# A change to a kernel

A Trainium2 kernel in raw Bass. Each change is traced through the code before it is run; then its result is given, and at the end why.

## The inputs

From the reference program:

~~~python
kernel_name = 'mk_flamingo_gated_d1_seqx_r8_bae4a1'
~~~

The reference program's inputs, by name, type and shape:

~~~text
x: float32 [8, 128, 256]
ctx_2048: float32 [8, 128, 256]
g_xattn: float32 [1]
g_ffn: float32 [1]
L0_xattn_ssm_kernel: float32 [16, 256]
L0_xattn_D: float32 [16]
L0_ffn_w_gate: float32 [1024, 256]
L0_ffn_w_up: float32 [1024, 256]
L0_ffn_w_down: float32 [256, 1024]
~~~

## The kernel

This version passes the check below.

~~~python
from contextlib import ExitStack
import concourse.bass as bass
from concourse import mybir
ALU = mybir.AluOpType
ACT = mybir.ActivationFunctionType
F32 = mybir.dt.float32
BF16 = mybir.dt.bfloat16
AX_X = mybir.AxisListType.X
LN_EPS = 1e-5
Q_EPS = 1e-5
ROUND = 12582912.0
P = 128
HD = 8
HB = HD // 2
PAIRS = 3 * HB * HB
GH = 4
def gated_block(nc, x, ctx_in, g_xattn, g_ffn, filt, D, w_gate, w_up, w_down, out):
    B, S, L = x.shape
    H = filt.shape[0]
    F = w_gate.shape[0]
    NH = 2
    BH = B // NH
    NP = B // 2
    LB = L // P
    KT = L // P
    FT = F // P
    NG = H // GH
    ROWS = LB * BH
    SLOTS = HD
    ACC = SLOTS // 4
    FW = 512
    NF = F // FW
    assert S == P and L == 2 * P and B == 8 and H * HD == P and F == 2 * FW
    with ExitStack() as ctx:
        def sb(name, shape, dt=F32):
            return ctx.enter_context(nc.sbuf_tensor(name, shape, dt))
        def ps(name, shape):
            return ctx.enter_context(nc.psum_tensor(name, shape, F32))
        def sem(name):
            return ctx.enter_context(nc.semaphore(name))
        x_sb = sb("x_sb", [P, B, L])
        ident = sb("ident", [P, P])
        flip = sb("flip", [P, P])
        identb = sb("identb", [P, P], BF16)
        skip = sb("skip", [H, 1])
        toep = sb("toep", [P, H, L])
        kT = sb("kT", [P, NH, NG, ROWS, GH, HD])
        qT = sb("qT", [P, NH, ROWS, H, HD])
        kk = sb("kk", [P, NH, NG, ROWS, GH, PAIRS])
        prod = sb("prod", [P, NH, SLOTS, ROWS, P])
        late = prod[:, 1].rearrange("p s r n -> p (s r n)")
        WN = F * L // P
        xn = late[:, WN:2 * WN].rearrange("p (b l) -> p b l", b=B)
        ctx_sb = sb("ctx_sb", [P, B, L])
        wint = [kT[:, 0].rearrange("p g r h i -> p (g r h i)").bitcast(BF16), sb("wint1", [P, WN], BF16)[:],
                sb("wint2", [P, WN], BF16)[:]]
        wgT = sb("wgT", [P, KT, F], BF16)
        wuT = sb("wuT", [P, KT, F], BF16)
        wdT = sb("wdT", [P, FT, L], BF16)
        x1 = ctx_sb
        ones = sb("ones", [P, P])
        free = kk[:, 0].rearrange("p g r h c -> p (g r h c)")
        ln2 = free[:, 0:B * L].rearrange("p (b l) -> p b l", b=B)
        xq = free[:, B * L:B * L * 3 // 2].bitcast(BF16).rearrange("p (b l) -> p b l", b=B)
        xqT = free[:, B * L * 3 // 2:2 * B * L].bitcast(BF16).rearrange("p (b k t) -> p b k t", b=B, k=KT)
        sig = sb("sig", [P, 2, FW])
        ffn = sb("ffn", [P, 2 * WN])
        hid = [ffn[:, 0:F], ffn[:, F:2 * F], free[:, 2 * B * L:2 * B * L + F], free[:, 2 * B * L + F:2 * B * L + 2 * F]]
        hq = ffn[:, 2 * F:3 * F].bitcast(BF16).rearrange("p (n f) -> p n f", n=2)
        hqT = ffn[:, 3 * F:4 * F].bitcast(BF16).rearrange("p (n f t) -> p n f t", n=2, t=P)
        wraw = [late[:, 0:WN], ffn[:, 0:WN], ffn[:, WN:2 * WN]]
        sigf = sig[:].rearrange("p n c -> p (n c)")
        filt_sb = sigf[0:H, 0:L]
        taps = sigf[0:H, L:2 * L + P]
        junk = sigf.bitcast(BF16)
        y_sb = x_sb
        gains = sb("gains", [P, 2])
        tg = sb("tg", [P, 2])
        warm = sb("warm", [P, 1])
        stats = sb("stats", [P, B, 6])
        mv = sb("mv", [P, B, 2])
        rstd = sb("rstd", [P, B])
        veps = sb("veps", [P, B])
        neghalf = sb("neghalf", [P, B])
        stats2 = sb("stats2", [P, B, 6])
        mv2 = sb("mv2", [P, B, 2])
        rstd2 = sb("rstd2", [P, B])
        veps2 = sb("veps2", [P, B])
        negmean = sb("negmean", [P, BH])
        wabs = sb("wabs", [P, 3])
        wscale = sb("wscale", [P, 3])
        winv = sb("winv", [P, 3])
        dscale = sb("dscale", [P, 1])
        roundc = sb("roundc", [P, 1])
        unround = sb("unround", [P, 1])
        amax = sb("amax", [P, B])
        xs = sb("xs", [P, B])
        xinv = sb("xinv", [P, B])
        xrec = sb("xrec", [P, B])
        gs = sb("gs", [P, B])
        us = sb("us", [P, B])
        hm = sb("hm", [P, B])
        hs = sb("hs", [P, B])
        xam = sb("xam", [P, B])
        hrec = sb("hrec", [P, B])
        hinv = sb("hinv", [P, B])
        os_ = sb("os_", [P, B])
        taps_dram = nc.dram_tensor("taps_dram", (H, P + L), F32, kind="Internal").ap()
        conv = ps("conv", [P, 3, 512])
        gate = ps("gate", [P, 512])
        up = ps("up", [P, 2, 512])
        tr = ps("tr", [P, 512])
        acc = ps("acc", [P, 512])
        early = [gate[:], up[:, 0, :], up[:, 1, :], acc[:]]
        trb = tr[:].bitcast(BF16)
        turned = [b.bitcast(BF16) for b in early[0:3]]
        s_ctx = [sem(f"ctx_loaded{i}") for i in range(NH)]
        s_x = [sem(f"x_loaded{i}") for i in range(NH)]
        s_taps = sem("taps_loaded")
        s_skip = sem("skip_loaded")
        s_tapsz = sem("taps_cleared")
        s_tapsd = sem("taps_added")
        s_tapsw = sem("taps_written")
        s_toep = [sem(f"toep_loaded{i}") for i in range(NG)]
        s_g = sem("gains_loaded")
        s_w = [sem(f"w_loaded{i}") for i in range(3)]
        s_const = sem("constants_set")
        s_ident = sem("ident_set")
        s_tg = sem("tanh_done")
        s_st = sem("ln1_stats")
        s_mv = sem("ln1_meanvar")
        s_rs = sem("ln1_rstd")
        s_vp = sem("ln1_veps")
        s_xn = sem("ln1_done")
        s_early = sem("early_transposed")
        s_earlyc = sem("early_copied")
        s_kk0 = sem("first_pairs_formed")
        s_kk = sem("pairs_formed")
        s_conv = sem("head_convolved")
        s_prod = sem("head_products")
        s_add1 = sem("addends_halved_once")
        s_add = sem("addends_halved")
        s_wabs = sem("w_abs_summed")
        s_wsum = sem("w_abs_total")
        s_wsc = sem("w_scales")
        s_dsc = sem("down_scale")
        s_wround = sem("w_rounded")
        s_wT = sem("w_turned")
        s_wTc = sem("w_turned_copied")
        s_wint = sem("w_integers")
        s_mix = sem("pair_mixed")
        s_x1 = sem("residual_done")
        s_mv2 = sem("ln2_meanvar")
        s_ln2 = sem("x_scale_chain")
        s_gs = sem("gate_scale_done")
        s_nm = sem("negated_mean")
        s_center = sem("x1_centred")
        s_xinv = sem("x_inverse_scale")
        s_lnr = sem("x_rounded")
        s_vp2 = sem("ln2_veps")
        s_rs2 = sem("ln2_rstd")
        s_xq = sem("x_quantised")
        s_xqp = sem("xq_transposed")
        s_xqT = sem("xq_copied")
        s_gate = sem("gate_done")
        s_up = sem("up_done")
        s_sig = sem("sigmoid_done")
        s_hid = sem("hidden_done")
        s_hch = sem("hidden_scale_chain")
        s_os = sem("out_scale_done")
        s_hr = sem("hidden_rounded")
        s_hq = sem("hidden_quantised")
        s_hp = sem("hidden_transposed")
        s_hT = sem("hidden_copied")
        s_y = sem("ffn_done")
        s_fin = sem("final_done")
        s_out = sem("out_stored")
        block = ctx.enter_context(nc.Block())
        WSUM_AT = {0: 6, 1: 9, 2: 14}
        TURN_W_AT = {0: -1, 1: 1, 2: 5}
        MIX_AT = 4
        XQ_AT = 9
        GU_AT = {0: 10, 1: 12, 2: 14}
        @block.sync
        def _(sp):
            def load_half(dst, src, s, done):
                sp.dma_start(dst[:, s * BH:(s + 1) * BH, :],
                             src[s * BH:(s + 1) * BH].rearrange("b p l -> p b l")).then_inc(done, 16)
            sp.dma_start(filt_sb, filt).then_inc(s_taps, 16)
            load_half(ctx_sb, ctx_in, 0, s_ctx[0])
            load_half(x_sb, x, 0, s_x[0])
            sp.wait_ge(s_tapsd, 2)
            sp.dma_start(taps_dram, taps).then_inc(s_tapsw, 16)
            load_half(ctx_sb, ctx_in, 1, s_ctx[1])
            sp.wait_ge(s_tapsw, 16)
            def load_toep(g):
                sp.dma_start(toep[:, g * GH:(g + 1) * GH], bass.AP(
                    taps_dram.tensor, g * GH * (P + L), [[1, P], [P + L, GH], [1, L]])).then_inc(s_toep[g], 16)
            def load_weight(i, w):
                sp.dma_start(wraw[i].rearrange("p (t d) -> p t d", d=w.shape[1]),
                             w.rearrange("(t p) d -> p t d", p=P)).then_inc(s_w[i], 16)
            load_toep(0)
            load_half(x_sb, x, 1, s_x[1])
            load_toep(1)
            load_weight(0, w_gate)
            load_toep(2)
            load_weight(1, w_up)
            load_toep(3)
            load_weight(2, w_down)
            for t in range(B):
                sp.wait_ge(s_fin, t + 1)
                sp.dma_start(out[t], y_sb[:, t, :]).then_inc(s_out, 16)
            sp.wait_ge(s_out, 16 * B)
        def hidden_bank(t):
            return (tr[:] if t < BH or t % 2 == 0 else conv[:, 0, :]).bitcast(BF16)
        def out_bank(t):
            return (acc[:] if t < BH or t % 2 == 0 else conv[:, 1, :])[:, 0:L]
        def gate_bank(n):
            return gate[:] if n < NF * BH or n % 2 == 0 else conv[:, 2, :]
        def mix_bank(p):
            return (acc[:], tr[:], conv[:, 0, :], conv[:, 1, :])[p]
        def form_pairs(eng, s, g):
            kg = kT[:, s, g].rearrange("p r h i -> p (r h) i")
            og = kk[:, s, g].rearrange("p r h c -> p (r h) c")
            n = ROWS * GH
            for blk, i0, j0 in ((0, 0, 0), (1, HB, HB), (2, 0, HB)):
                o = og[:, :, blk * HB * HB:(blk + 1) * HB * HB].rearrange("p n (i j) -> p n i j", i=HB)
                a = kg[:, :, i0:i0 + HB].unsqueeze(3).to_broadcast([P, n, HB, HB])
                b = kg[:, :, j0:j0 + HB].unsqueeze(2).to_broadcast([P, n, HB, HB])
                last = eng.tensor_tensor(o, a, b, ALU.mult)
            return last
        @block.gpsimd
        def _(pool):
            pool.dma_start(skip[:], D.unsqueeze(1)).then_inc(s_skip, 16)
            nc.gpsimd.memset(ident[:], 0.0).then_inc(s_const, 1)
            nc.gpsimd.memset(identb[:], 0.0).then_inc(s_const, 1)
            nc.gpsimd.memset(flip[:], 0.0).then_inc(s_const, 1)
            pool.wait_ge(s_const, 3)
            nc.gpsimd.affine_select(out=ident[:], in_=ident[:], compare_op=ALU.not_equal, fill=1.0,
                                    base=0, pattern=[[-1, P]], channel_multiplier=1).then_inc(s_ident, 1)
            nc.gpsimd.affine_select(out=identb[:], in_=identb[:], compare_op=ALU.not_equal, fill=1.0,
                                    base=0, pattern=[[-1, P]], channel_multiplier=1).then_inc(s_ident, 1)
            nc.gpsimd.affine_select(out=flip[:], in_=flip[:], compare_op=ALU.not_equal, fill=1.0,
                                    base=1 - P, pattern=[[1, P]], channel_multiplier=1).then_inc(s_ident, 1)
            pool.dma_start(gains[:, 0:1], g_xattn.unsqueeze(0).to_broadcast([P, 1])).then_inc(s_g, 16)
            pool.dma_start(gains[:, 1:2], g_ffn.unsqueeze(0).to_broadcast([P, 1])).then_inc(s_g, 16)
            nc.gpsimd.memset(neghalf[:], -0.5).then_inc(s_const, 1)
            nc.gpsimd.memset(ones[:], 1.0).then_inc(s_const, 1)
            pool.wait_ge(s_const, 5)
            def rstd_of_half(s):
                pool.wait_ge(s_vp, s + 1)
                half = slice(s * BH, (s + 1) * BH)
                nc.gpsimd.tensor_tensor(rstd[:, half], veps[:, half], neghalf[:, half], ALU.pow).then_inc(s_rs, 1)
            def pairs(s, g):
                form_pairs(nc.gpsimd, s, g).then_inc(s_kk, 1)
            halved = [0]
            def halve(s, h0, n=GH):
                pool.wait_ge(s_prod, s * H + h0 + n)
                c = slice(h0 * HD, (h0 + n) * HD)
                lo = prod[:, s, 0:4, :, c].rearrange("p s r (h a j) -> p (s r) h a j", a=2, j=HB)
                hi = prod[:, s, 4:8, :, c].rearrange("p s r (h a j) -> p (s r) h a j", a=2, j=HB)
                for a in range(2):
                    nc.gpsimd.tensor_tensor(lo[:, :, :, a], lo[:, :, :, a], hi[:, :, :, 1 - a], ALU.add).then_inc(s_add1, 1)
                halved[0] += 1
                pool.wait_ge(s_add1, 2 * halved[0])
                nc.gpsimd.tensor_tensor(prod[:, s, 0:2, :, c], prod[:, s, 0:2, :, c], prod[:, s, 2:4, :, c],
                                        ALU.add).then_inc(s_add, 1)
            def rstd_of(n, b0, nb):
                pool.wait_ge(s_vp2, n + 1)
                nc.gpsimd.tensor_tensor(rstd2[:, b0:b0 + nb], veps2[:, b0:b0 + nb], neghalf[:, 0:nb],
                                        ALU.pow).then_inc(s_rs2, 1)
            def integers(t):
                pool.wait_ge(s_hr, t + 1)
                if t >= 2:
                    pool.wait_ge(s_hp, t - 1)
                nc.gpsimd.tensor_scalar(hq[:, t % 2, :], hid[t % 4], -ROUND, 1.0, ALU.add,
                                        ALU.mult).then_inc(s_hq, 1)
            rstd_of_half(0)
            pool.wait_ge(s_earlyc, 2)
            pairs(0, 1)
            pairs(0, 3)
            rstd_of_half(1)
            pool.wait_ge(s_earlyc, 4)
            pairs(1, 0)
            halve(0, 0)
            pairs(1, 1)
            halve(0, 4)
            halve(0, 8)
            halve(0, 12, 2)
            halve(0, 14, 2)
            pairs(1, 2)
            pairs(1, 3)
            rstd_of(0, 0, 4)
            halve(1, 0)
            halve(1, 4)
            integers(0)
            halve(1, 8)
            integers(1)
            halve(1, 12, 2)
            halve(1, 14, 2)
            integers(2)
            integers(3)
            rstd_of(1, 4, 2)
            rstd_of(2, 6, 2)
            for t in range(BH, B):
                integers(t)
        @block.scalar
        def _(act):
            def copy_k(n, s, lb):
                act.wait_ge(s_early, n + 1)
                nc.scalar.copy(kT[:, s, :, lb * BH:(lb + 1) * BH].rearrange("p g b h i -> p b g (h i)"),
                               early[n % 4].rearrange("p (b g c) -> p b g c", b=BH, g=NG)).then_inc(s_earlyc, 1)
            def copy_q(n, s, lb):
                act.wait_ge(s_early, n + 1)
                nc.scalar.copy(qT[:, s, lb * BH:(lb + 1) * BH].rearrange("p b h i -> p (b h i)"),
                               early[n % 4]).then_inc(s_earlyc, 1)
            def sum_abs(i):
                act.wait_ge(s_w[i], 16)
                if i:
                    act.wait_ge(s_wabs, i)
                else:
                    act.wait_ge(s_tapsw, 16)
                nc.scalar.activation(junk, wraw[i], ACT.Abs, accum_out=wabs[:, i:i + 1]).then_inc(s_wabs, 1)
            def round_weight(i):
                act.wait_ge(s_wsc, 2 * (i + 1))
                nc.scalar.activation(wraw[i], wraw[i], ACT.Identity, bias=roundc[:],
                                     scale=winv[:, i:i + 1]).then_inc(s_wround, 1)
            def sign_weight(i):
                act.wait_ge(s_wround, i + 1)
                if i == 0:
                    act.wait_ge(s_kk, NG // 2)
                    act.wait_ge(s_kk0, NG // 2)
                nc.scalar.activation(wint[i], wraw[i], ACT.Sign, bias=unround[:]).then_inc(s_wint, 1)
            def copy_weight(i):
                for c in range(2):
                    n = 2 * i + c
                    act.wait_ge(s_wT, n + 1)
                    dst = (wgT, wuT)[i][:, c, :] if i < 2 else \
                        wdT[:, c * 4:(c + 1) * 4, :].rearrange("p f o -> p (f o)")
                    nc.scalar.copy(dst, turned[n % 3]).then_inc(s_wTc, 1)
            act.wait_ge(s_tapsz, 3)
            nc.scalar.activation(warm[:], roundc[:], ACT.Sigmoid)
            for lb in range(LB):
                copy_k(lb, 0, lb)
            for lb in range(LB):
                copy_k(2 + lb, 1, lb)
            act.wait_ge(s_g, 32)
            nc.scalar.activation(tg[:], gains[:], ACT.Tanh).then_inc(s_tg, 1)
            act.wait_ge(s_tapsz, 3)
            for lb in range(LB):
                copy_q(4 + lb, 0, lb)
            sum_abs(0)
            for lb in range(LB):
                copy_q(6 + lb, 1, lb)
            sum_abs(1)
            round_weight(0)
            sign_weight(0)
            sum_abs(2)
            round_weight(1)
            sign_weight(1)
            copy_weight(0)
            round_weight(2)
            sign_weight(2)
            copy_weight(1)
            copy_weight(2)
            act.wait_ge(s_nm, 1)
            for b in range(BH):
                nc.scalar.activation(ln2[:, b], x1[:, b], ACT.Identity, bias=negmean[:, b:b + 1]).then_inc(s_center, 1)
            act.wait_ge(s_xinv, 1)
            for b in range(BH):
                nc.scalar.activation(ln2[:, b], ln2[:, b], ACT.Identity, bias=roundc[:],
                                     scale=xinv[:, b:b + 1]).then_inc(s_lnr, 1)
            act.wait_ge(s_lnr, BH)
            nc.scalar.activation(xq[:, 0:BH].rearrange("p b l -> p (b l)"), ln2[:, 0:BH].rearrange("p b l -> p (b l)"),
                                 ACT.Identity, bias=unround[:]).then_inc(s_xq, 1)
            def copy_xq(n, b0, nb):
                act.wait_ge(s_xqp, n + 1)
                nc.scalar.copy(xqT[:, b0:b0 + nb].rearrange("p b k t -> p (b k t)"), trb[:, 0:nb * L]).then_inc(s_xqT, 1)
            def sigmoid(t):
                for f in range(NF):
                    n = NF * t + f
                    act.wait_ge(s_gate, n + 1)
                    if n >= 2:
                        act.wait_ge(s_hid, n - 1)
                    nc.scalar.activation(sig[:, n % 2, :], gate_bank(n), ACT.Sigmoid,
                                         scale=gs[:, t:t + 1]).then_inc(s_sig, 1)
            def round_hidden(t):
                act.wait_ge(s_hch, 4 * (t + 1))
                nc.scalar.activation(hid[t % 4], hid[t % 4], ACT.Identity, bias=roundc[:],
                                     scale=hinv[:, t:t + 1]).then_inc(s_hr, 1)
            def copy_hidden(t):
                act.wait_ge(s_hp, t + 1)
                if t >= 2:
                    act.wait_ge(s_y, t - 1)
                nc.scalar.copy(hqT[:, t % 2].rearrange("p f t -> p (f t)"), hidden_bank(t)).then_inc(s_hT, 1)
            act.wait_ge(s_wabs, 3)
            act.wait_ge(s_gs, 1)
            copy_xq(0, 0, 4)
            sigmoid(0)
            sigmoid(1)
            round_hidden(0)
            copy_hidden(0)
            sigmoid(2)
            round_hidden(1)
            copy_hidden(1)
            sigmoid(3)
            round_hidden(2)
            copy_hidden(2)
            round_hidden(3)
            copy_hidden(3)
            copy_xq(1, 4, 2)
            act.wait_ge(s_gs, 2)
            sigmoid(4)
            copy_xq(2, 6, 2)
            sigmoid(5)
            round_hidden(4)
            act.wait_ge(s_gs, 3)
            copy_hidden(4)
            sigmoid(6)
            round_hidden(5)
            copy_hidden(5)
            sigmoid(7)
            round_hidden(6)
            copy_hidden(6)
            round_hidden(7)
            copy_hidden(7)
        @block.vector
        def _(dve):
            nc.vector.memset(taps, 0.0).then_inc(s_tapsz, 1)
            nc.vector.memset(roundc[:], ROUND).then_inc(s_tapsz, 1)
            nc.vector.memset(unround[:], -ROUND).then_inc(s_tapsz, 1)
            dve.wait_ge(s_taps, 16)
            dve.wait_ge(s_skip, 16)
            dve.wait_ge(s_tapsz, 3)
            nc.vector.tensor_copy(taps[:, 0:L], filt_sb[:, ::-1]).then_inc(s_tapsd, 1)
            dve.wait_ge(s_tapsd, 1)
            nc.vector.tensor_tensor(taps[:, L - 1:L], taps[:, L - 1:L], skip[:], ALU.add).then_inc(s_tapsd, 1)
            def ln_stats(s):
                half = slice(s * BH, (s + 1) * BH)
                dve.wait_ge(s_x[s], 16)
                for b in range(s * BH, (s + 1) * BH):
                    nc.vector.bn_stats(stats[:, b], x_sb[:, b]).then_inc(s_st, 1)
                dve.wait_ge(s_st, (s + 1) * BH)
                for b in range(s * BH, (s + 1) * BH):
                    nc.vector.bn_aggr(mv[:, b], stats[:, b]).then_inc(s_mv, 1)
                dve.wait_ge(s_mv, (s + 1) * BH)
                nc.vector.tensor_scalar(veps[:, half], mv[:, half, 1], LN_EPS, None, ALU.add).then_inc(s_vp, 1)
            def ln_apply(s):
                dve.wait_ge(s_rs, s + 1)
                for b in range(s * BH, (s + 1) * BH):
                    nc.vector.tensor_scalar(xn[:, b].rearrange("p (a l) -> p a l", a=LB)[:, :, ::-1],
                                            x_sb[:, b].rearrange("p (a l) -> p a l", a=LB), mv[:, b, 0:1],
                                            rstd[:, b:b + 1], ALU.subtract, ALU.mult).then_inc(s_xn, 1)
            ln_stats(0)
            dve.wait_ge(s_earlyc, 2)
            form_pairs(nc.vector, 0, 0).then_inc(s_kk0, 1)
            ln_apply(0)
            form_pairs(nc.vector, 0, 2).then_inc(s_kk0, 1)
            ln_stats(1)
            def products(s, h):
                n = s * H + h
                dve.wait_ge(s_conv, n + 1)
                z = conv[:, n % 3, 0:ROWS * PAIRS].rearrange("p (r c) -> p r c", r=ROWS)
                zac = z[:, :, 0:2 * HB * HB].rearrange("p r (i j) -> p r i j", i=HD)
                zb = z[:, :, 2 * HB * HB:PAIRS].rearrange("p r (i j) -> p r i j", i=HB)
                q = qT[:, s, :, h]
                pr = prod[:, s, :, :, h * HD:(h + 1) * HD].rearrange("p s r j -> p r s j")
                nc.vector.tensor_tensor(pr[:, :, :, 0:HB], q.unsqueeze(3).to_broadcast([P, ROWS, HD, HB]),
                                        zac, ALU.mult)
                nc.vector.tensor_tensor(pr[:, :, 0:HB, HB:HD], q[:, :, 0:HB].unsqueeze(3).to_broadcast([P, ROWS, HB, HB]),
                                        zb, ALU.mult)
                nc.vector.tensor_tensor(pr[:, :, HB:HD, HB:HD], q[:, :, HB:HD].unsqueeze(3).to_broadcast([P, ROWS, HB, HB]),
                                        zb.rearrange("p r i j -> p r j i"), ALU.mult).then_inc(s_prod, 1)
            def weight_scale(i):
                dve.wait_ge(s_wsum, i + 1)
                c = slice(i, i + 1)
                nc.vector.tensor_scalar(wscale[:, c], tr[:, c], 1.0 / (F * L), Q_EPS, ALU.mult, ALU.add).then_inc(s_wsc, 1)
                dve.wait_ge(s_wsc, 2 * i + 1)
                nc.vector.reciprocal(winv[:, c], wscale[:, c]).then_inc(s_wsc, 1)
            dve.wait_ge(s_earlyc, 6)
            for h in range(H):
                if h == 1:
                    ln_apply(1)
                for i in range(3):
                    if h == WSUM_AT[i] + 1:
                        weight_scale(i)
                products(0, h)
            dve.wait_ge(s_tg, 1)
            nc.vector.tensor_tensor(dscale[:], wscale[:, 2:3], tg[:, 1:2], ALU.mult).then_inc(s_dsc, 1)
            dve.wait_ge(s_wint, 1)
            def residual(p):
                dve.wait_ge(s_mix, p + 1)
                two = slice(2 * p, 2 * p + 2)
                nc.vector.scalar_tensor_tensor(
                    out=x1[:, two].rearrange("p b l -> p (b l)"), in0=mix_bank(p), scalar=tg[:, 0:1],
                    in1=x_sb[:, two].rearrange("p b l -> p (b l)"), op0=ALU.mult, op1=ALU.add).then_inc(s_x1, 1)
                dve.wait_ge(s_x1, p + 1)
                for b in (2 * p, 2 * p + 1):
                    nc.vector.bn_stats(stats2[:, b], x1[:, b]).then_inc(s_mv2, 1)
            def mean_var(b0, nb):
                dve.wait_ge(s_mv2, 2 * b0 + nb)
                for b in range(b0, b0 + nb):
                    nc.vector.bn_aggr(mv2[:, b], stats2[:, b]).then_inc(s_mv2, 1)
                dve.wait_ge(s_mv2, 2 * (b0 + nb))
                nc.vector.tensor_scalar(veps2[:, b0:b0 + nb], mv2[:, b0:b0 + nb, 1], LN_EPS, None, ALU.add).then_inc(s_vp2, 1)
            ln2_steps = [0]
            def quantise_first():
                bs = slice(0, BH)
                def step(ins):
                    ins.then_inc(s_ln2, 1)
                    ln2_steps[0] += 1
                    dve.wait_ge(s_ln2, ln2_steps[0])
                dve.wait_ge(s_center, BH)
                step(nc.vector.tensor_reduce(amax[:, bs], ln2[:, bs], AX_X, ALU.max, apply_absolute_value=True))
                dve.wait_ge(s_rs2, 1)
                step(nc.vector.tensor_tensor(xam[:, bs], amax[:, bs], rstd2[:, bs], ALU.mult))
                step(nc.vector.tensor_scalar(xs[:, bs], xam[:, bs], Q_EPS, 1.0 / 127, ALU.max, ALU.mult))
                step(nc.vector.reciprocal(xrec[:, bs], xs[:, bs]))
                nc.vector.tensor_tensor(xinv[:, bs], xrec[:, bs], rstd2[:, bs], ALU.mult).then_inc(s_xinv, 1)
                nc.vector.tensor_scalar(gs[:, bs], xs[:, bs], wscale[:, 0:1], None, ALU.mult).then_inc(s_gs, 1)
                step(nc.vector.tensor_scalar(us[:, bs], xs[:, bs], wscale[:, 1:2], None, ALU.mult))
            def quantise_x(n, b0, nb):
                bs = slice(b0, b0 + nb)
                def step(ins, wait=True):
                    ins.then_inc(s_ln2, 1)
                    ln2_steps[0] += 1
                    if wait:
                        dve.wait_ge(s_ln2, ln2_steps[0])
                for b in range(b0, b0 + nb):
                    step(nc.vector.tensor_scalar(ln2[:, b], x1[:, b], mv2[:, b, 0:1], None, ALU.subtract), b == b0 + nb - 1)
                step(nc.vector.tensor_reduce(amax[:, bs], ln2[:, bs], AX_X, ALU.max, apply_absolute_value=True))
                dve.wait_ge(s_rs2, n + 1)
                step(nc.vector.tensor_tensor(xam[:, bs], amax[:, bs], rstd2[:, bs], ALU.mult))
                step(nc.vector.tensor_scalar(xs[:, bs], xam[:, bs], Q_EPS, 1.0 / 127, ALU.max, ALU.mult))
                step(nc.vector.reciprocal(xrec[:, bs], xs[:, bs]))
                step(nc.vector.tensor_tensor(xinv[:, bs], xrec[:, bs], rstd2[:, bs], ALU.mult))
                for b in range(b0, b0 + nb):
                    step(nc.vector.tensor_scalar(ln2[:, b], ln2[:, b], xinv[:, b:b + 1], ROUND, ALU.mult, ALU.add),
                         b == b0 + nb - 1)
                nc.vector.tensor_scalar(xq[:, bs].rearrange("p b l -> p (b l)"), ln2[:, bs].rearrange("p b l -> p (b l)"),
                                        -ROUND, None, ALU.add).then_inc(s_xq, 1)
                nc.vector.tensor_scalar(gs[:, bs], xs[:, bs], wscale[:, 0:1], None, ALU.mult).then_inc(s_gs, 1)
                step(nc.vector.tensor_scalar(us[:, bs], xs[:, bs], wscale[:, 1:2], None, ALU.mult), False)
            def hidden(t):
                for f in range(NF):
                    n = NF * t + f
                    dve.wait_ge(s_sig, n + 1)
                    dve.wait_ge(s_up, n + 1)
                    if t >= 4:
                        dve.wait_ge(s_hq, t - 3)
                    elif n == 0:
                        dve.wait_ge(s_wint, 3)
                    nc.vector.tensor_tensor(hid[t % 4][:, f * FW:(f + 1) * FW], up[:, n % 2, :],
                                            sig[:, n % 2, :], ALU.mult).then_inc(s_hid, 1)
                dve.wait_ge(s_hid, NF * (t + 1))
                c = slice(t, t + 1)
                def step(k, ins):
                    ins.then_inc(s_hch, 1)
                    dve.wait_ge(s_hch, 4 * t + k)
                dve.wait_ge(s_ln2, us_ready[t])
                step(1, nc.vector.tensor_reduce(hm[:, c], hid[t % 4], AX_X, ALU.max, apply_absolute_value=True))
                step(2, nc.vector.tensor_scalar(hs[:, c], hm[:, c], us[:, c], Q_EPS, ALU.mult, ALU.max))
                step(3, nc.vector.reciprocal(hrec[:, c], hs[:, c]))
                nc.vector.tensor_scalar(hinv[:, c], hrec[:, c], us[:, c], 127.0, ALU.mult, ALU.mult).then_inc(s_hch, 1)
                nc.vector.tensor_scalar(os_[:, c], hs[:, c], dscale[:], 1.0 / 127, ALU.mult, ALU.mult).then_inc(s_os, 1)
            def final(t):
                dve.wait_ge(s_y, t + 1)
                dve.wait_ge(s_os, t + 1)
                nc.vector.scalar_tensor_tensor(
                    out=y_sb[:, t], in0=out_bank(t), scalar=os_[:, t:t + 1],
                    in1=x1[:, t], op0=ALU.mult, op1=ALU.add).then_inc(s_fin, 1)
            us_ready = {}
            for k in range(H):
                products(1, k)
                if k == MIX_AT:
                    residual(0)
                if k == MIX_AT + 1:
                    residual(1)
                    mean_var(0, 4)
                    nc.vector.tensor_scalar(negmean[:], mv2[:, 0:BH, 0], -1.0, None, ALU.mult).then_inc(s_nm, 1)
                if k == MIX_AT + 3:
                    quantise_first()
                    us_ready |= {t: ln2_steps[0] for t in range(4)}
                for t in range(BH):
                    if k == GU_AT.get(t, H) + 1:
                        hidden(t)
            final(0)
            hidden(3)
            final(1)
            residual(2)
            mean_var(4, 2)
            residual(3)
            mean_var(6, 2)
            quantise_x(1, 4, 2)
            us_ready |= {t: ln2_steps[0] for t in (4, 5)}
            final(2)
            quantise_x(2, 6, 2)
            us_ready |= {t: ln2_steps[0] for t in (6, 7)}
            final(3)
            hidden(4)
            hidden(5)
            hidden(6)
            final(4)
            hidden(7)
            final(5)
            final(6)
            final(7)
        @block.tensor
        def _(pe):
            def turn_input(n, src, b0, lb):
                if n >= 4:
                    pe.wait_ge(s_earlyc, n - 3)
                for i in range(BH):
                    block_in = src[:, b0 + i, lb * P:(lb + 1) * P]
                    last = nc.tensor.transpose(early[n % 4][:, i * P:(i + 1) * P], block_in, ident[:])
                last.then_inc(s_early, 1)
            pe.wait_ge(s_ident, 3)
            pe.wait_ge(s_ctx[0], 16)
            for lb in range(LB):
                turn_input(lb, ctx_sb, 0, lb)
            pe.wait_ge(s_ctx[1], 16)
            for lb in range(LB):
                turn_input(2 + lb, ctx_sb, BH, lb)
            pe.wait_ge(s_xn, BH)
            for lb in range(LB):
                turn_input(4 + lb, xn, 0, lb)
            def convolve(s, h):
                n = s * H + h
                if h % GH == 0:
                    g = h // GH
                    if s == 0:
                        pe.wait_ge(s_toep[g], 16)
                    if s == 0 and g % 2 == 0:
                        pe.wait_ge(s_kk0, g // 2 + 1)
                    else:
                        pe.wait_ge(s_kk, s * NG // 2 + (g // 2 if s == 0 else g) + 1)
                if n >= 3:
                    pe.wait_ge(s_prod, n - 2)
                z = conv[:, n % 3, 0:ROWS * PAIRS]
                pairs = kk[:, s, h // GH, :, h % GH, :]
                half = BH * PAIRS
                nc.tensor.matmul(z[:, half:2 * half], toep[:, h, 0:P], pairs[:, 0:BH], start=True, stop=False,
                                 skip_group_check=True)
                nc.tensor.matmul(z, toep[:, h, P:L], pairs, start=False, stop=True,
                                 skip_group_check=True).then_inc(s_conv, 1)
            def sum_weight(i):
                pe.wait_ge(s_wabs, i + 1)
                pe.wait_ge(s_const, 5)
                if i:
                    pe.wait_ge(s_wsc, 2 * i - 1)
                nc.tensor.matmul(tr[:, i:i + 1], ones[:], wabs[:, i:i + 1], start=True, stop=True).then_inc(s_wsum, 1)
            def turn_weight(i):
                pe.wait_ge(s_wint, i + 1)
                for c in range(2):
                    n = 2 * i + c
                    if n >= 3:
                        pe.wait_ge(s_wTc, n - 2)
                    for q in range(8):
                        if i < 2:
                            src = wint[i][:, q * L + c * P:q * L + (c + 1) * P]
                        else:
                            f, o = c * 4 + q // 2, q % 2
                            src = wint[i][:, o * F + f * P:o * F + (f + 1) * P]
                        last = nc.tensor.transpose(turned[n % 3][:, q * P:(q + 1) * P], src, identb[:])
                    last.then_inc(s_wT, 1)
            for h in range(H):
                convolve(0, h)
                if h == 2:
                    pe.wait_ge(s_xn, 2 * BH)
                    for lb in range(LB):
                        turn_input(6 + lb, xn, BH, lb)
                for i in range(3):
                    if h == WSUM_AT[i]:
                        sum_weight(i)
            pe.wait_ge(s_earlyc, 8)
            turn_weight(0)
            def mix(p):
                s = p // 2
                pe.wait_ge(s_add, (NG + 1) * (s + 1))
                dst = mix_bank(p)
                for i in range(2):
                    for lb in range(LB):
                        c = (i * LB + lb) * P
                        for a in range(ACC):
                            last = nc.tensor.matmul(dst[:, c:c + P], prod[:, s, a, lb * BH + 2 * (p % 2) + i, :], flip[:],
                                                    start=(a == 0), stop=(a == ACC - 1))
                last.then_inc(s_mix, 1)
            def turn_xq(n, b0, nb):
                pe.wait_ge(s_xq, n + 1)
                for b in range(nb):
                    for k in range(KT):
                        c = (b * KT + k) * P
                        last = nc.tensor.transpose(trb[:, c:c + P], xq[:, b0 + b, k * P:(k + 1) * P], identb[:])
                last.then_inc(s_xqp, 1)
            def gate_up(t):
                if t in (0, 4, 6):
                    pe.wait_ge(s_xqT, {0: 1, 4: 2, 6: 3}[t])
                if t == 0:
                    pe.wait_ge(s_wTc, 6)
                for f in range(NF):
                    n = NF * t + f
                    if n:
                        pe.wait_ge(s_sig, n if n <= NF * BH else n - 1)
                    for k in range(KT):
                        last = nc.tensor.matmul(gate_bank(n), xqT[:, t, k, :], wgT[:, k, f * FW:(f + 1) * FW],
                                                start=(k == 0), stop=(k == KT - 1))
                    last.then_inc(s_gate, 1)
                    if n >= 2:
                        pe.wait_ge(s_hid, n - 1)
                    for k in range(KT):
                        last = nc.tensor.matmul(up[:, n % 2, :], xqT[:, t, k, :], wuT[:, k, f * FW:(f + 1) * FW],
                                                start=(k == 0), stop=(k == KT - 1))
                    last.then_inc(s_up, 1)
            def turn_hidden(t):
                pe.wait_ge(s_hq, t + 1)
                for f in range(FT):
                    last = nc.tensor.transpose(hidden_bank(t)[:, f * P:(f + 1) * P], hq[:, t % 2, f * P:(f + 1) * P], identb[:])
                last.then_inc(s_hp, 1)
            def down(t):
                pe.wait_ge(s_hT, t + 1)
                if 0 < t <= BH:
                    pe.wait_ge(s_fin, t)
                elif t > BH + 1:
                    pe.wait_ge(s_fin, t - 1)
                elif t == 0:
                    pe.wait_ge(s_x1, 2)
                for f in range(FT):
                    last = nc.tensor.matmul(out_bank(t), hqT[:, t % 2, f, :], wdT[:, f, :],
                                            start=(f == 0), stop=(f == FT - 1))
                last.then_inc(s_y, 1)
            for k in range(H):
                convolve(1, k)
                for i in range(3):
                    if k == TURN_W_AT[i]:
                        turn_weight(i)
                if k == MIX_AT:
                    mix(0)
                    mix(1)
                if k == XQ_AT:
                    turn_xq(0, 0, 4)
                for t in range(BH):
                    if k == GU_AT.get(t):
                        if t == 2:
                            turn_hidden(0)
                        gate_up(t)
            down(0)
            pe.wait_ge(s_hT, 1)
            turn_hidden(1)
            gate_up(3)
            down(1)
            pe.wait_ge(s_prod, 2 * H)
            mix(2)
            mix(3)
            pe.wait_ge(s_hT, 2)
            turn_hidden(2)
            down(2)
            pe.wait_ge(s_hT, 3)
            turn_hidden(3)
            down(3)
            pe.wait_ge(s_hT, 4)
            turn_xq(1, 4, 2)
            gate_up(4)
            pe.wait_ge(s_xqT, 2)
            turn_xq(2, 6, 2)
            gate_up(5)
            pe.wait_ge(s_xqT, 3)
            turn_hidden(4)
            gate_up(6)
            down(4)
            pe.wait_ge(s_x1, 4)
            turn_hidden(5)
            gate_up(7)
            down(5)
            pe.wait_ge(s_hT, 5)
            turn_hidden(6)
            down(6)
            pe.wait_ge(s_hT, 6)
            turn_hidden(7)
            down(7)
_INS = ['x', 'ctx_2048', 'g_xattn', 'g_ffn', 'L0_xattn_ssm_kernel', 'L0_xattn_D', 'L0_ffn_w_gate', 'L0_ffn_w_up',
        'L0_ffn_w_down']
def kernel(**inputs):
    import numpy as np
    import concourse.bacc as bacc
    from concourse.bass_utils import run_bass_kernel_spmd
    nc = bacc.Bacc("TRN2", target_bir_lowering=False, num_devices=1)
    arrays, args = {}, []
    for name in _INS:
        a = np.ascontiguousarray(inputs[name])
        arrays[name] = a
        args.append(nc.dram_tensor(name, a.shape, mybir.dt.from_np(a.dtype), kind="ExternalInput").ap())
    x = inputs['x']
    args.append(nc.dram_tensor("out", x.shape, F32, kind="ExternalOutput").ap())
    gated_block(nc, *args)
    r = run_bass_kernel_spmd(nc, [arrays], core_ids=[0])
    return r.results[0]["out"]
~~~

## The check

Each version is built for the chip and then run in the instruction-level simulator with its race detector on. The run must end, and the outputs must be finite and agree with the reference within bounds. A version can fail by a data race, a semaphore race, a deadlock, NaN or inf, wrong values, a read of memory that it has not written, or a refusal by the build. The simulator fills memory that was never written with NaN and refuses most reads of bytes that still belong to an earlier tile.

## Change 1, to the kernel above

~~~diff
--- before.py
+++ after.py
@@ -112,7 +112,6 @@
         tr = ps("tr", [P, 512])
         acc = ps("acc", [P, 512])
         early = [gate[:], up[:, 0, :], up[:, 1, :], acc[:]]
-        trb = tr[:].bitcast(BF16)
         turned = [b.bitcast(BF16) for b in early[0:3]]
         s_ctx = [sem(f"ctx_loaded{i}") for i in range(NH)]
         s_x = [sem(f"x_loaded{i}") for i in range(NH)]
@@ -179,8 +178,8 @@
         WSUM_AT = {0: 6, 1: 9, 2: 14}
         TURN_W_AT = {0: -1, 1: 1, 2: 5}
         MIX_AT = 4
-        XQ_AT = 9
-        GU_AT = {0: 10, 1: 12, 2: 14}
+        XQ_AT = 11
+        GU_AT = {0: 12, 1: 14}
         @block.sync
         def _(sp):
             def load_half(dst, src, s, done):
@@ -213,6 +212,8 @@
             sp.wait_ge(s_out, 16 * B)
         def hidden_bank(t):
             return (tr[:] if t < BH or t % 2 == 0 else conv[:, 0, :]).bitcast(BF16)
+        def xq_bank(n):
+            return (tr[:], conv[:, 2, :], conv[:, 2, :])[n].bitcast(BF16)
         def out_bank(t):
             return (acc[:] if t < BH or t % 2 == 0 else conv[:, 1, :])[:, 0:L]
         def gate_bank(n):
@@ -279,8 +280,8 @@
             pool.wait_ge(s_earlyc, 2)
             pairs(0, 1)
             pairs(0, 3)
+            pool.wait_ge(s_earlyc, 4)
             rstd_of_half(1)
-            pool.wait_ge(s_earlyc, 4)
             pairs(1, 0)
             halve(0, 0)
             pairs(1, 1)
@@ -293,16 +294,15 @@
             rstd_of(0, 0, 4)
             halve(1, 0)
             halve(1, 4)
+            halve(1, 8)
             integers(0)
-            halve(1, 8)
-            integers(1)
             halve(1, 12, 2)
             halve(1, 14, 2)
+            integers(1)
             integers(2)
-            integers(3)
             rstd_of(1, 4, 2)
             rstd_of(2, 6, 2)
-            for t in range(BH, B):
+            for t in range(BH - 1, B):
                 integers(t)
         @block.scalar
         def _(act):
@@ -375,7 +375,7 @@
                                  ACT.Identity, bias=unround[:]).then_inc(s_xq, 1)
             def copy_xq(n, b0, nb):
                 act.wait_ge(s_xqp, n + 1)
-                nc.scalar.copy(xqT[:, b0:b0 + nb].rearrange("p b k t -> p (b k t)"), trb[:, 0:nb * L]).then_inc(s_xqT, 1)
+                nc.scalar.copy(xqT[:, b0:b0 + nb].rearrange("p b k t -> p (b k t)"), xq_bank(n)[:, 0:nb * L]).then_inc(s_xqT, 1)
             def sigmoid(t):
                 for f in range(NF):
                     n = NF * t + f
@@ -405,21 +405,21 @@
             copy_hidden(1)
             sigmoid(3)
             round_hidden(2)
+            round_hidden(3)
             copy_hidden(2)
-            round_hidden(3)
-            copy_hidden(3)
             copy_xq(1, 4, 2)
             act.wait_ge(s_gs, 2)
+            copy_hidden(3)
             sigmoid(4)
             copy_xq(2, 6, 2)
             sigmoid(5)
             round_hidden(4)
             act.wait_ge(s_gs, 3)
+            sigmoid(6)
             copy_hidden(4)
-            sigmoid(6)
             round_hidden(5)
+            sigmoid(7)
             copy_hidden(5)
-            sigmoid(7)
             round_hidden(6)
             copy_hidden(6)
             round_hidden(7)
@@ -456,7 +456,6 @@
             form_pairs(nc.vector, 0, 0).then_inc(s_kk0, 1)
             ln_apply(0)
             form_pairs(nc.vector, 0, 2).then_inc(s_kk0, 1)
-            ln_stats(1)
             def products(s, h):
                 n = s * H + h
                 dve.wait_ge(s_conv, n + 1)
@@ -480,6 +479,8 @@
             dve.wait_ge(s_earlyc, 6)
             for h in range(H):
                 if h == 1:
+                    ln_stats(1)
+                if h == 3:
                     ln_apply(1)
                 for i in range(3):
                     if h == WSUM_AT[i] + 1:
@@ -584,13 +585,14 @@
                 for t in range(BH):
                     if k == GU_AT.get(t, H) + 1:
                         hidden(t)
+            hidden(2)
             final(0)
-            hidden(3)
-            final(1)
             residual(2)
             mean_var(4, 2)
             residual(3)
             mean_var(6, 2)
+            hidden(3)
+            final(1)
             quantise_x(1, 4, 2)
             us_ready |= {t: ln2_steps[0] for t in (4, 5)}
             final(2)
@@ -621,9 +623,6 @@
             pe.wait_ge(s_ctx[1], 16)
             for lb in range(LB):
                 turn_input(2 + lb, ctx_sb, BH, lb)
-            pe.wait_ge(s_xn, BH)
-            for lb in range(LB):
-                turn_input(4 + lb, xn, 0, lb)
             def convolve(s, h):
                 n = s * H + h
                 if h % GH == 0:
@@ -665,7 +664,11 @@
                     last.then_inc(s_wT, 1)
             for h in range(H):
                 convolve(0, h)
-                if h == 2:
+                if h == 0:
+                    pe.wait_ge(s_xn, BH)
+                    for lb in range(LB):
+                        turn_input(4 + lb, xn, 0, lb)
+                if h == 5:
                     pe.wait_ge(s_xn, 2 * BH)
                     for lb in range(LB):
                         turn_input(6 + lb, xn, BH, lb)
@@ -687,10 +690,12 @@
                 last.then_inc(s_mix, 1)
             def turn_xq(n, b0, nb):
                 pe.wait_ge(s_xq, n + 1)
+                if n == 2:
+                    pe.wait_ge(s_sig, NF * 4 + 2)
                 for b in range(nb):
                     for k in range(KT):
                         c = (b * KT + k) * P
-                        last = nc.tensor.transpose(trb[:, c:c + P], xq[:, b0 + b, k * P:(k + 1) * P], identb[:])
+                        last = nc.tensor.transpose(xq_bank(n)[:, c:c + P], xq[:, b0 + b, k * P:(k + 1) * P], identb[:])
                 last.then_inc(s_xqp, 1)
             def gate_up(t):
                 if t in (0, 4, 6):
@@ -740,36 +745,34 @@
                     turn_xq(0, 0, 4)
                 for t in range(BH):
                     if k == GU_AT.get(t):
-                        if t == 2:
-                            turn_hidden(0)
                         gate_up(t)
+            turn_hidden(0)
+            gate_up(2)
             down(0)
+            pe.wait_ge(s_prod, 2 * H)
+            mix(2)
+            mix(3)
             pe.wait_ge(s_hT, 1)
             turn_hidden(1)
             gate_up(3)
             down(1)
-            pe.wait_ge(s_prod, 2 * H)
-            mix(2)
-            mix(3)
             pe.wait_ge(s_hT, 2)
             turn_hidden(2)
             down(2)
             pe.wait_ge(s_hT, 3)
             turn_hidden(3)
-            down(3)
-            pe.wait_ge(s_hT, 4)
             turn_xq(1, 4, 2)
             gate_up(4)
-            pe.wait_ge(s_xqT, 2)
+            down(3)
             turn_xq(2, 6, 2)
             gate_up(5)
             pe.wait_ge(s_xqT, 3)
+            gate_up(6)
             turn_hidden(4)
-            gate_up(6)
             down(4)
+            gate_up(7)
             pe.wait_ge(s_x1, 4)
             turn_hidden(5)
-            gate_up(7)
             down(5)
             pe.wait_ge(s_hT, 5)
             turn_hidden(6)
~~~

### Trace

1. The diff, hunk by hunk.
- `trb` removed. `XQ_AT` moves 9 to 11, and `GU_AT` becomes {0: 12, 1: 14}.
- `xq_bank(n)` added: `tr` for n=0, `conv[:, 2, :]` for n=1 and 2.
- Pool: the `s_earlyc` 4 wait moves ahead of `rstd_of_half(1)`; `integers` moves among the `halve` calls, and `integers(3)` goes after `rstd_of(2, 6, 2)`.
- ACT: `copy_xq` reads `xq_bank(n)`; `round_hidden(3)`, `copy_hidden(3)`, `sigmoid(6)` and `sigmoid(7)` move.
- DVE: `ln_stats(1)` goes to h=1, `ln_apply(1)` to h=3; `hidden(2)` and `hidden(3)` move in the tail.
- PE: the first xn turns go after `convolve(0, 0)`, the second to h=5; `turn_xq` waits `s_sig` for n=2 and writes `xq_bank(n)`.
- PE tail: reordered; the waits `s_hT` 4 and `s_xqT` 2 go.

2. Does the later `ln_stats(1)` deadlock the first half? Pool waits `s_earlyc` 4, then `s_vp` 2, which DVE raises at h=1 after `products(0, 0)`. That needs `s_earlyc` 6 and `s_conv` 1. PE issues `convolve(0, 0)` before turns 4 and 5, and these wait for `s_xn` 4 from `ln_apply(0)`, which sits ahead of DVE's `s_earlyc` 6 wait. Turns 4 and 5 then feed `copy_q` and give 6. Pool's `pairs(0, 1)` and `pairs(0, 3)` precede its new wait, so h=4 and h=12 are served. At h=5 PE waits `s_xn` 8; DVE reaches `ln_apply(1)` after products 0 to 2, whose convolutions are already issued. The chain advances.

3. Are the early banks safe at the new places? Turn 4 waits `s_earlyc` 1 and turn 7 waits 4, by `pe.wait_ge(s_earlyc, n - 3)`. Each bank's preceding copy is therefore complete. `sum_abs(0)` follows `copy_q(4)` and `copy_q(5)`, and `sum_weight(0)` at h=6 follows both; `sum_abs(1)` follows copies 6 and 7, whose turns are issued at h=5, before the h=9 sum. No cycle.

4. Second half, to the end of the convolutions. `turn_xq(0)` at k=11 uses `tr`, last read by `residual(1)`, which feeds the quantisation behind `s_xq` 1. `gate_up(0)` at k=12 waits `s_xqT` 1. `gate_up(1)` at k=14 waits `s_hid` 1 and 2, from DVE's `hidden(0)` after `products(1, 13)`; convolution 29 is already issued. `hidden(1)` runs after `products(1, 15)`. `turn_hidden(0)` waits `s_hq` 1, behind `halve(1, 8)`, which needs `s_prod` 28. All are reached. `gate_up(2)` needs `s_hid` 3 and 4 from `hidden(1)`, also reached.

5. Tail order, first part. DVE runs `hidden(2)`, `final(0)`, `residual(2)`, `residual(3)`, `hidden(3)`, `final(1)`. PE supplies `gate_up(2)`, `down(0)`, `mix(2)`, `mix(3)`, `turn_hidden(1)`, `gate_up(3)`, `down(1)`. `mix` needs `s_add` 10; Pool does `integers(0)` and then its last two halvings, with nothing circular. Pool's `rstd_of(1)` and `rstd_of(2)` need only the two `mean_var` calls, both ahead of `hidden(3)`, so `integers(3)` is reached after `round_hidden(3)`. ACT's `round_hidden(3)` before `copy_hidden(2)` needs `s_hch` 16 from `hidden(3)`, independent of that copy.

6. `turn_xq(1, 4, 2)` writes `conv[:, 2, :]`. The convolution bank was last used by n=29, and `pe.wait_ge(s_prod, 2 * H)` closes its reader. `mix(2)` and `mix(3)` use banks 0 and 1 of `conv`. In `gate_up(4)`, n=8 uses `gate` and n=9 uses `conv[:, 2, :]`; its entry waits `s_xqT` 2, so `copy_xq(1)` has finished. Closed.

7. `turn_xq(2, 6, 2)` writes the same bank after `gate_up(4)`. The reader of n=9 is `sigmoid(4)`, second half. The added wait is `NF * 4 + 2` = 10, and n=9's sigmoid raises `s_sig` to 10. Closed.

8. What next writes that bank? `gate_up(5)` has n=10 and n=11; `gate_bank(11)` is `conv[:, 2, :]`. Does anything order that write after `copy_xq(2, 6, 2)`, which reads the transposes from the bank on ACT? The entry wait is `if t in (0, 4, 6)`, which skips t=5. For n=10 the wait is `s_sig` 9, then `s_hid` 9 before its `up` matmul. For n=11, `n if n <= NF * BH else n - 1` gives `s_sig` 10, already met by step 7. ACT issues `sigmoid(4)` (reaching 10), then `copy_xq(2, 6, 2)`, then `sigmoid(5)` (11 and 12). A count of 10 precedes the copy.

9. Could `s_hid` 9 carry the order? It comes from `hidden(4)` f=0, which waits `s_sig` 9, `s_up` 9 and `s_hq` 1. DVE's preceding `final(3)` waits `s_y` 4, from `down(3)`, issued before `turn_xq(2)`; `quantise_x(2)` gives `s_xq` 3, which precedes the copy. None contains an increment made at or after `copy_xq(2)`. The next `s_xqT` wait is `pe.wait_ge(s_xqT, 3)`, placed after `gate_up(5)`. Thus the n=11 matmul and the ACT read share one PSUM bank with no ordering. The Trainium skill's PSUM page states that engines touching one bank and quadrant together collide, and that the hardware does not arbitrate. Here the matmul also has `start=True` and overwrites columns 0 to 511, while the bf16 transposes for tiles 6 and 7 occupy the first 256 fp32 words.

10. Remaining places. `down(3)` waits `s_hT` 4 itself, replacing the removed wait before `tr` is reused by `turn_hidden(4)`. `turn_xq(2)`'s removed `s_xqT` 2 is covered by `gate_up(4)`. `gate_up(6)` before `turn_hidden(4)` needs `s_hid` 11 and 12 from `hidden(5)`, whose hidden slot needs `s_hq` 2. `gate_up(7)` needs 13 and 14 from `hidden(6)`, before `final(4)` on DVE, with `s_hq` 3. ACT issues `sigmoid(6)` before `copy_hidden(4)`, matching PE. No cycle, and the other reused banks are guarded.

11. Forecast: the run proceeds without a hang to `gate_up(5)`, where the write to `conv[:, 2, :]` is unordered against `copy_xq(2, 6, 2)`. The absent order holds on every schedule; wrong values are only possible if the copy is late. The race detector should report the PSUM access pair first.

Verdict before the run: it fails with a data race (chance of passing: 5 in 100).

### Result

The version failed with a data race.

~~~text
PsumBankConflict: PSUM bank conflict (core 0): PE WRITE(conv) and the earlier Activation READ(conv) both use PSUM bank 2, partitions 0-31, and nothing orders them: the earlier instruction is Activation instruction #55 and engine PE is only synchronized with Activation instructions through #54.
Prior Instruction I-331 : ACT TensorCopy wait:S[xq_transposed]>=3 out=[dt.bfloat16@kk_set+7680:[[24576, 128], [1, 512]]] in=[dt.bfloat16@conv_set+2048:[[3072, 128], [1, 512]]]  update:S[xq_copied]++1
Current Instruction I-1237 :  PE Matmult wait:S[sigmoid_done]>=10 out=[dt.float32@conv_set+1024:[[1536, 128], [1, 512]]] in=[dt.bfloat16@wgT_set+512:[[2048, 128], [1, 512]], dt.bfloat16@kk_set+7424:[[24576, 128], [1, 128]]] start_tensor_calc=True stop_tensor_calc=False tile_size=(128, 128) tile_position=(0, 0) 
~~~

## Trying a fix

Steps 8 and 9 found this fault: I-331 is `copy_xq(2, 6, 2)`, reading `conv[:, 2, :]`; I-1237 is n=11's first matmul in `gate_up(5)`, holding only `sigmoid_done` 10. The existing `s_xqT` 3 wait must precede `gate_up(5)`.

~~~diff
--- before.py
+++ after.py
@@ -766,6 +766,6 @@
             down(3)
             turn_xq(2, 6, 2)
+            pe.wait_ge(s_xqT, 3)
             gate_up(5)
-            pe.wait_ge(s_xqT, 3)
             gate_up(6)
             turn_hidden(4)
~~~

Count 3 of `s_xqT` is raised by `copy_xq(2, 6, 2)` itself, so n=11 starts after the read. That copy needs `turn_xq(2, 6, 2)` and `sigmoid(4)`, both fed by PE work issued before the wait, so no cycle arises. n=13 inherits the order, and its own wait on `s_sig` 12 covers n=11. The remaining risk is a later conflict in the reordered tail that the first stop hid; the recount of its banks shows none. Chance of passing: 93 in 100.

The patched version passed the check.

The run passed, so the `s_xqT` 3 wait closes the conflict and no second fault showed behind it; the patched version was not run on a chip. It cures the fault and keeps the change. It gives up some overlap: n=10, which uses `gate` and `up[:, 0, :]`, now also waits for `copy_xq(2, 6, 2)`. A wait inside `gate_up` just before n=11's gate matmuls would spare n=10; that place was not tried.

## Why change 1 failed

The Trainium skill's PSUM page gives the rule: two engines that share a bank and quadrant need an order between them, and the chip does not arbitrate.

The first kernel turned all three groups through `trb` on `tr`, whose next writer after the third group was `turn_hidden(4)`, so `pe.wait_ge(s_xqT, 3)` could stand after `gate_up(5)`. If the accesses overlap, a chip could raise `PSUM_COLLISION` or return wrong data; if the matmul writes first, the copy reads gate sums in place of the transposes.

The trace in hindsight. Steps 8 and 9 decided it: n=11 waits for `s_sig` 10, which precedes the copy, and `s_hid` 9 carries nothing from it. Recounted, these hold: `s_prod` 28 for `halve(1, 8)`, `s_add` 10, `s_hch` 16, the last convolution in bank 2 of `conv` at n=29, and 256 fp32 words for the transposes of two tiles.

The first result settles the missing order but stops during `gate_up(5)`, so it leaves step 10's account of the later tail open. The patched version ran to the end and passed, which agrees with that account.

To carry over. When a change moves a staging buffer to another PSUM bank, find the next writer of the new bank and check that its waits cover the reader's completion, since the old wait may stand after that writer.
